# A change to a kernel

A Trainium2 kernel in raw Bass. Each change is traced through the code before it is run; then its result is given, and at the end why.

## The inputs

From the reference program:

~~~python
kernel_name = 'mk_macaron_d1_jaxref_r8_110c62'
~~~

The reference program's inputs, by name, type and shape:

~~~text
L0_attn_hidden_states: float32 [1, 2048, 128]
L0_attn_Wq: float32 [128, 128]
L0_attn_Wk: float32 [128, 128]
L0_attn_Wv: float32 [128, 128]
L0_attn_Wg: float32 [128, 128]
L0_attn_Wo: float32 [128, 128]
L0_attn_sk_w1: float32 [128, 16]
L0_attn_sk_w2: float32 [16, 256]
L0_attn_sk_b2: float32 [256]
L0_attn_sv_w1: float32 [128, 16]
L0_attn_sv_w2: float32 [16, 256]
L0_attn_sv_b2: float32 [256]
L0_attn_gnorm_w: float32 [32]
L0_ffn_shared_gate: float32 [256, 128]
L0_ffn_shared_up: float32 [256, 128]
L0_ffn_shared_down: float32 [128, 256]
L0_ffn_gate_w: float32 [8, 128, 256]
L0_ffn_up_w: float32 [8, 128, 256]
L0_ffn_down_w: float32 [8, 256, 128]
L0_ffn_router_w: float32 [8, 128]
L0_ffn_routing_bias: float32 [8]
~~~

## The kernel

This version passes the check below. Parts that the changes do not touch are left out, as marked.

~~~python
from contextlib import ExitStack
import numpy as np
import concourse.bass as bass
from concourse import mybir
ALU = mybir.AluOpType
ACT = mybir.ActivationFunctionType
F32 = mybir.dt.float32
F16 = mybir.dt.float16
BF16 = mybir.dt.bfloat16
U32 = mybir.dt.uint32
AX_X = mybir.AxisListType.X
P = 128
T = 2048
D = 128
NC = T // P
GT = 4
NG = NC // GT
GW = GT * P
ER = 8
E = ER + 1
I = 256
IH = I // P
EW = 3 * I
H = 4
DK = D // H
M = 64
LOW = 16
HM = H * M
EPS = 1e-5
CLAMP = 32.0
SLOT_ROWS = 6 * LOW + 2
STACK = 3 * DK
STACK_AT = H * STACK + 2 * DK
XS = 64.0
WS = 64.0
HS = 16.0
WF = 3
SPF = NG * E
FIRST = ([(0, g) for g in range(NG)] + [(e, g) for e in range(1, E) for g in (0, 1)]
         + [(e, 2) for e in range(1, E)] + [(e, 3) for e in range(1, E)])
LAST = [max(s for s in range(SPF) if FIRST[s][1] == g) for g in range(NG)]
PREP = [IH * LAST[0] + 6, IH * LAST[0] + 16, IH * LAST[2] + 6]
RING = 4
BY_POOL = 2
C_ID = 0
C_TRI = C_ID + P
C_REST = C_TRI + P
C_LOW = C_REST + P
C_PART = C_LOW + 1
C_HEAD = C_PART + 1
C_IOTA = C_HEAD + H
C_COS = C_IOTA + ER
C_SIN = C_COS + NC * DK // 2
C_END = C_SIN + NC * DK // 2
def by_vector(f, g):
    return 2 if f == 2 or (f, g) in ((0, 0), (1, NG - 1)) else 0
# ... lines 57 to 73 left out
def macaron_kernel(nc, x_in, consts, w_ffn, w_router, router_bias, w_qkvg, w_low, w_slots, w_out, gnorm, out):
    x_d = x_in.rearrange("(g c p) d -> g p c d", p=P, c=GT)
    out_d = out.rearrange("(g c p) d -> g p c d", p=P, c=GT)
    with ExitStack() as ctx:
        def sb(name, shape, dt=F32):
            return ctx.enter_context(nc.sbuf_tensor(name, shape, dt))
        def sem(name):
            return ctx.enter_context(nc.semaphore(name))
# ... lines 82 to 166 left out
        bank = [ctx.enter_context(nc.psum_tensor(f"bank{b}", [P, 512], F32)) for b in range(8)]
# ... lines 168 to 171 left out
        v_ps, g_ps = [bank[6]] * 3 + [bank[1]], [bank[7]] * 4
        state_ps, sum_ps, qk_ps, slots_ps, s_ps, c_ps, vturn_ps, oturn_ps = bank
        q_t_ps = slots_ps[:, 0:P]
        ksum_ps = sum_ps[:, 0:HM]
        qk_t_ps = qk_ps[:, :].bitcast(F16)
        logit_ps, o_ps = s_ps[:, 0:HM], c_ps[:, 0:P]
        vslot_t_ps, proj_ps = vturn_ps[:, 0:HM], vturn_ps[:, HM:2 * HM]
        o_t_ps, y_ps, p_t_ps = oturn_ps[:, 0:P], oturn_ps[:, P:2 * P], oturn_ps[:, HM:2 * HM]
        def stacked(q_block, k_block):
            at, step = q_block * DK, STACK_AT + (k_block - q_block) * DK
            return qk_parts[:, at:at + 2 * step].rearrange("p (a r) -> p a r", a=2)[:, :, 0:H * STACK].rearrange(
                "p a (h r) -> p a h r", h=H)[:, :, :, 0:DK]
# ... lines 184 to 202 left out
        names = ("low_turned low_hi_done low_lo_done v_projected v_copied g_projected gate_silu gate_ready "
                 "projected slots_done clip_done slots_exp rope_parts qk_done "
                 "qk_hi_done qk_lo_done qk_turned qk_t_copied q_t_copied "
                 "s_done vslot_turned vslot_copied sums_done s_mask_done raw_copied state_copied logits_done sums_ln sums_guess "
                 "sums_prod sums_inv sums_added back_done "
                 "blocks_set v_summed "
                 "logit_scaled min_done prob_done prob_summed pinv_done p_turned p_scaled "
                 "a_done a_mask_done o_done o1_done sq_done ss_done o_var_done orstd_done o2_done o3_done o_turned o_copied y_done y_added")
        S = {n: sem(n) for n in names.split()}
# ... lines 212 to 239 left out
        def _(act):
            act.dma_start(wf[:, 0, :], w_ffn[0]).then_inc(experts_loaded[0], 16)
            def split_router():
                act.wait_ge(router_loaded, 32)
                act.activation(wr_hi[:, :], wr[:, :], ACT.Copy, scale=WS).then_inc(wr_hi_done, 1)
            def split_shared():
                act.wait_ge(experts_loaded[0], 16)
                act.activation(w_hi[:, 0, :], wf[:, 0, :], ACT.Copy, scale=WS).then_inc(whi0_done, 1)
            def split_expert(e):
                act.wait_ge(experts_loaded[e], 16)
                act.activation(w_hi[:, e, :], wf[:, e % WF, :], ACT.Copy, scale=WS).then_inc(ehi_done, 1)
            def apply(k, g, first=0, end=None):
                act.wait_ge(shift_done, NG * k + g + 1)
                if NG * k + g >= 2:
                    act.wait_ge(xt_turned, NG * k + g - 1)
                last = GT - by_vector(k, g) if k or g == 0 else GT - BY_POOL
                for c in range(first, last if end is None else end):
                    i = act.activation(xn[:, g % 2, c, :], x[:, g * GT + c, :], ACT.Identity,
                                       bias=shift[:, g, c:c + 1], scale=rstd[:, g, c:c + 1])
                if end is None or end == last:
                    i.then_inc(xn_done, 1)
            def high(k, g):
# ... lines 262 to 282 left out
            def half(s, slot, ih):
                gate_half(s, ih)
                high_half(s, slot, ih)
            def scores(f):
                act.wait_ge(z_done, f + 1)
                act.activation(score[:, :, :], score_z[:, :, :], ACT.Sigmoid).then_inc(score_done, 1)
                act.preload_act_table(ACT.Silu)
# ... lines 290 to 295 left out
            def value_copy(g):
                act.wait_ge(S["v_projected"], g + 1)
                act.activation(v_all[:, g * GT:(g + 1) * GT, :], v_ps[g][:, :].rearrange("p (c d) -> p c d", d=D), ACT.Copy,
                               scale=1.0 / (XS * WS)).then_inc(S["v_copied"], 1)
            def gate_silu(g):
                act.wait_ge(S["g_projected"], g + 1)
                act.activation(gate_raw[:, g * GT:(g + 1) * GT, :], g_ps[g][:, :].rearrange("p (c d) -> p c d", d=D), ACT.Silu,
                               scale=1.0 / (XS * WS)).then_inc(S["gate_silu"], 1)
            def first_ffn():
# ... lines 305 to 321 left out
                for u in range(2 * IH, IH * SPF):
                    gate_half(u // IH, u % IH)
                    high_half((u - 1) // IH, (u - 1) // IH % NG, (u - 1) % IH)
                    if u % 4 == 0 and 4 <= u <= 4 * (E - 1):
                        split_expert(u // 4)
                    if u == 5:
                        scores(0)
                    for g in range(NG - 1):
                        if u == PREP[g] + 3:
                            apply(1, g, 0, 2)
                        elif u == PREP[g] + 4:
                            apply(1, g, 2, GT)
                        elif u == PREP[g] + 6:
                            high(1, g)
                        elif u == PREP[g] + 9:
                            low_copy(g)
                        elif u == PREP[g] + 10:
                            value_copy(g)
                        elif u == PREP[g] + 12:
                            gate_silu(g)
                high_half(SPF - 1, NG - 1, 1)
            def second_ffn():
                with act.Fori(1, E) as e:
                    for g in range(NG):
                        s = SPF + NG * e + g
                        gate_half(s, 0)
                        high_half(s - 1, (g - 1) % NG, 1)
                        gate_half(s, 1)
                        high_half(s, g, 0)
                high_half(IH * SPF - 1, NG - 1, 1)
            def slots_exponent(c, p, n):
                act.wait_ge(S["clip_done"], c + 1)
                if n >= 2:
                    act.wait_ge(S["back_done"], c - 1)
                    act.wait_ge(S["sums_added"], c - 1)
                act.activation(slots[:, p, :], clipped[:, p, :], ACT.Exp, scale=1.0 / WS).then_inc(S["slots_exp"], 1)
            def qk_high(c, p, n):
                act.wait_ge(S["qk_done"], c + 1)
                if n >= 1:
                    act.wait_ge(S["qk_turned"], c)
                act.activation(stacked(0, 0), qk[:, p, :].rearrange("p (a h d) -> p a h d", a=2, h=H), ACT.Copy)
                act.activation(stacked(1, 2), qk[:, p, :].rearrange("p (a h d) -> p a h d", a=2, h=H), ACT.Copy).then_inc(S["qk_hi_done"], 1)
            def copy_qk_parts(c, p, n):
                act.wait_ge(S["qk_turned"], c + 1)
                if n >= 2:
                    act.wait_ge(S["s_done"], c - 1)
                act.activation(qk_t[0:STACK, p, :, :], qk_t_ps[0:STACK, :].rearrange("p (a t) -> p a t", a=2 * H), ACT.Copy).then_inc(S["qk_t_copied"], 1)
            def copy_q(c, p, n):
                act.wait_ge(S["qk_turned"], c + 1)
                act.activation(q_t[:, p, :], q_t_ps, ACT.Copy).then_inc(S["q_t_copied"], 1)
            def sums_log(c, p, n):
                act.wait_ge(S["sums_done"], c + 1)
                if n >= 1:
                    act.wait_ge(S["sums_inv"], c)
                act.activation(slot_ln[:, 0:HM], ksum_ps, ACT.Ln)
                act.wait_ge(S["v_summed"], c + 1)
                act.activation(slot_ln[:, HM:2 * HM], v_sums[:, p, :, :].rearrange("p a t -> p (a t)"), ACT.Ln).then_inc(S["sums_ln"], 1)
            def sums_first_inverse(c, p, n):
                act.wait_ge(S["sums_ln"], c + 1)
                act.activation(slot_i0[:, :], slot_ln[:, :], ACT.Exp, scale=-1.0).then_inc(S["sums_guess"], 1)
            def copy_value_slots(c, p, n):
                act.wait_ge(S["vslot_turned"], c + 1)
                act.wait_ge(S["v_summed"], c + 1)
                if n >= 2:
                    act.wait_ge(S["a_done"], c - 1)
                for j in range(2):
                    rows = slice(j * M, (j + 1) * M)
                    i = act.activation(vslot_t[rows, p, :, j, :], vslot_t_ps[rows, :].rearrange("p (a b) -> p a b", a=2), ACT.Copy)
                i.then_inc(S["vslot_copied"], 1)
            def copy_state(c, p, n):
                if n >= 1:
                    act.wait_ge(S["back_done"], c)
                    if n >= 2:
                        act.wait_ge(S["state_copied"], c - 1)
                    act.activation(state_raw[:, :], state_ps[:, 0:HM + 4 * DK], ACT.Copy).then_inc(S["raw_copied"], 1)
            def soft_exp(c, p, n):
                act.wait_ge(S["min_done"], c + 1)
                if n >= 1:
                    act.wait_ge(S["p_turned"], c)
                    act.wait_ge(S["prob_summed"], c)
                for h in range(H):
                    hs = slice(h * M, (h + 1) * M)
                    i = act.activation(prob[:, hs], logit[:, hs], ACT.Exp, scale=-1.0, bias=logit_min[:, h:h + 1])
                i.then_inc(S["prob_done"], 1)
            def o_square(c, p, n):
                act.wait_ge(S["o1_done"], c + 1)
                if n >= 1:
                    act.wait_ge(S["ss_done"], c)
                act.activation(o_sq[:, :], o1[:, :], ACT.Square).then_inc(S["sq_done"], 1)
            def copy_o(c, p, n):
                act.wait_ge(S["o_turned"], c + 1)
                if n >= 1:
                    act.wait_ge(S["y_done"], c)
                act.activation(o_t[:, :], o_t_ps, ACT.Copy).then_inc(S["o_copied"], 1)
            def attn_step(i, n):
                front, mid, last, end = stages(i, n)
                if mid:
                    sums_log(*mid)
                if mid:
                    sums_first_inverse(*mid)
                if front:
                    qk_high(*front)
                if front:
                    copy_state(*front)
                if front:
                    slots_exponent(*front)
                if n == 1:
                    act.preload_act_table(ACT.Silu)
                    gate_silu(3)
                    act.preload_act_table_set("natural_log_exp_and_others")
                if end:
                    copy_o(*end)
                if front:
                    copy_qk_parts(*front)
                if front:
                    copy_value_slots(*front)
                if mid:
                    soft_exp(*mid)
                if last:
                    o_square(*last)
                if front:
                    copy_q(*front)
            act.preload_act_table(ACT.Silu)
            first_ffn()
            gate_silu(2)
            act.preload_act_table_set("natural_log_exp_and_others")
            zero = stages(0, 0)[0]
            qk_high(*zero)
            slots_exponent(*zero)
            apply(1, 3)
            copy_qk_parts(*zero)
            copy_value_slots(*zero)
            high(1, 3)
            copy_q(*zero)
            low_copy(3)
            value_copy(3)
            attention(act, attn_step)
            act.preload_act_table(ACT.Silu)
            fifteen, out14, out15 = stages(NC + 1, NC + 1)[2], stages(NC + 1, NC + 1)[3], stages(NC + 2, NC + 2)[3]
            apply(2, 0)
            copy_o(*out14)
            high(2, 0)
            o_square(*fifteen)
            apply(2, 1)
            copy_o(*out15)
            half(SPF + 0, 0, 0)
            high(2, 1)
            half(SPF + 0, 0, 1)
            apply(2, 2)
            half(SPF + 1, 1, 0)
            high(2, 2)
            apply(2, 3)
            half(SPF + 1, 1, 1)
            high(2, 3)
            half(SPF + 2, 2, 0)
            half(SPF + 2, 2, 1)
            act.preload_act_table(ACT.Sigmoid)
            scores(1)
            half(SPF + 3, 3, 0)
            gate_half(SPF + 3, 1)
            second_ffn()
        @block.gpsimd
        def _(pool):
            def root(dst, src, n):
                if n:
                    pool.wait_ge(rstd_done, n)
                nc.gpsimd.tensor_scalar(var_e[:, 0:dst.shape[1]], src, EPS, None, ALU.add).then_inc(var_done, 1)
                pool.wait_ge(var_done, n + 1)
                nc.gpsimd.tensor_tensor(dst, var_e[:, 0:dst.shape[1]], power[:, 0:dst.shape[1]], ALU.pow).then_inc(rstd_done, 1)
            def tokens(f, first, end):
                for g in range(first, end):
                    pool.wait_ge(mv_done, NG * f + g + 1)
                    if f and g == 0:
                        pool.wait_ge(xn_done, NG * f)
                    root(rstd[:, g, :], mv[:, g, :, 1], NG * f + g)
                    pool.wait_ge(rstd_done, NG * f + g + 1)
                    nc.gpsimd.tensor_tensor(shift[:, g, :], mv[:, g, :, 0], rstd[:, g, :], ALU.mult).then_inc(product_done, 1)
                    pool.wait_ge(product_done, NG * f + g + 1)
                    nc.gpsimd.tensor_tensor(shift[:, g, :], zeros[:, :], shift[:, g, :], ALU.subtract).then_inc(shift_done, 1)
            def apply(g):
                pool.wait_ge(shift_done, g + 1)
                if g >= 2:
                    pool.wait_ge(xt_turned, g - 1)
                for c in range(GT - BY_POOL, GT):
                    i = nc.gpsimd.tensor_scalar(xn[:, g % 2, c, :], x[:, g * GT + c, :], rstd[:, g, c:c + 1], shift[:, g, c:c + 1],
                                                ALU.mult, ALU.add)
                i.then_inc(xn_pool_done, 1)
            def rest_of(s, slot, ih):
                pool.wait_ge(hhi_done, IH * s + ih + 1)
                nc.gpsimd.tensor_tensor(h_lo[:, slot, ih, :], h32[:, (IH * slot + ih) % RING, :], h_hi[:, slot, ih, :],
                                        ALU.subtract).then_inc(hlo_done, 1)
# ... lines 513 to 518 left out
            def route_weights(f):
                pool.wait_ge(route_step, 8 * f + 7)
                if f:
                    pool.wait_ge(added, 2 * SPF)
                nc.gpsimd.tensor_tensor(wts[:, :, 1:E], pick[:, 0, :, :], pick[:, 1, :, :], ALU.add).then_inc(route_step, 1)
            def root_o(c, p, n):
                pool.wait_ge(S["o_var_done"], c + 1)
                if n >= 1:
                    pool.wait_ge(S["o3_done"], c)
                nc.gpsimd.tensor_tensor(o_rstd[:, :], o_var[:, :], power[:, 0:H], ALU.pow).then_inc(S["orstd_done"], 1)
            def scale_low(scaled):
                pool.wait_ge(attn_loaded, 16 * 9)
                nc.gpsimd.tensor_scalar(scaled, wlow[:, :].unsqueeze(1).broadcast_to([P, 3, 2 * LOW]), WS, None,
                                        ALU.mult).then_inc(wscaled, 1)
            def scale_qkvg(scaled):
                pool.wait_ge(wlo_done, 1)
                nc.gpsimd.tensor_scalar(scaled, wqkvg[:, :], WS, None, ALU.mult).then_inc(wscaled, 1)
            def split_high(hi, scaled, n):
                pool.wait_ge(wscaled, n + 1)
                nc.gpsimd.tensor_copy(hi, scaled).then_inc(whi_done, 1)
            def split_low(lo, scaled, hi, n):
                pool.wait_ge(whi_done, n + 1)
                nc.gpsimd.tensor_tensor(lo, scaled, hi, ALU.subtract).then_inc(wlo_done, 1)
            rows = slice(0, SLOT_ROWS)
            def scale_slots():
                pool.wait_ge(wlo_done, 2)
                nc.gpsimd.tensor_scalar(wsc[rows, :], wslots[rows, :], WS, None, ALU.mult).then_inc(wscaled, 1)
            def slots_part():
                pool.wait_ge(whi_done, 3)
                pool.wait_ge(consts_loaded, 16)
                nc.gpsimd.tensor_scalar(wslots[rows, :], wslots_hi[rows, :], cst[rows, C_PART:C_PART + 1], None, ALU.mult)
            def slots_low():
                nc.gpsimd.tensor_scalar(wsc[rows, :], wsc[rows, :], cst[rows, C_LOW:C_LOW + 1], None,
                                        ALU.mult).then_inc(wscaled, 1)
            def slots_stack():
                pool.wait_ge(wscaled, 4)
                nc.gpsimd.tensor_tensor(wslots_st[rows, :], wsc[rows, :], wslots[rows, :], ALU.add).then_inc(wlo_done, 1)
# ... lines 556 to 572 left out
            def ident_half():
                pool.wait_ge(ident_loaded, 16)
                nc.gpsimd.tensor_copy(ident16[:, :], ident).then_inc(ones_set, 1)
            def gates_of(g):
                pool.wait_ge(S["gate_silu"], g + 1)
                for c in range(g * GT, (g + 1) * GT):
                    i = nc.gpsimd.tensor_tensor(gates[:, c, :], gate_raw[:, c, :], gn[:, :], ALU.mult)
                i.then_inc(S["gate_ready"], 1)
# ... lines 581 to 652 left out
            def qk_low(c, p, n):
                pool.wait_ge(S["qk_hi_done"], c + 1)
                pool.wait_ge(S["qk_done"], c + 1)
                nc.gpsimd.tensor_tensor(stacked(2, 1), qk[:, p, :].rearrange("p (a h d) -> p a h d", a=2, h=H),
                                        stacked(0, 0), ALU.subtract).then_inc(S["qk_lo_done"], 1)
            def gate_o(c, p, n):
                pool.wait_ge(S["o1_done"], c + 1)
                if n >= 1:
                    pool.wait_ge(S["o3_done"], c)
                nc.gpsimd.tensor_tensor(o2[:, :], o1[:, :], gates[:, c, :], ALU.mult).then_inc(S["o2_done"], 1)
            def attn_step(i, n):
                front, mid, last, end = stages(i, n)
                if front:
                    rope_add(*front)
# ... lines 667 to 672 left out
                if n == 1:
                    gates_of(3)
                    pool.wait_ge(S["gate_ready"], NG)
                if last:
                    gate_o(*last)
            def before():
                tokens(2, 0, 1)
# ... lines 680 to 683 left out
            tokens(1, 3, NG)
            zero = stages(0, 0)[0]
            rope_add(*zero)
            qk_low(*zero)
            gates_of(2)
            attention(pool, attn_step, before)
# ... lines 690 to 697 left out
        def _(dve):
            def split_router():
                dve.wait_ge(wr_hi_done, 1)
                nc.vector.scalar_tensor_tensor(wr_lo[:, :], wr[:, :], WS, wr_hi[:, :], ALU.mult, ALU.subtract).then_inc(wr_split, 1)
            def split_shared():
                dve.wait_ge(whi0_done, 1)
                nc.vector.scalar_tensor_tensor(w_lo[:, 0, :], wf[:, 0, :], WS, w_hi[:, 0, :], ALU.mult, ALU.subtract).then_inc(wlo0_done, 1)
            def split_expert(e):
                dve.wait_ge(ehi_done, e)
                nc.vector.scalar_tensor_tensor(w_lo[:, e, :], wf[:, e % WF, :], WS, w_hi[:, e, :], ALU.mult, ALU.subtract).then_inc(elo_done, 1)
# ... lines 708 to 724 left out
            def moments(f, g):
                spread(f, g, 0, GT)
                gather(f, g)
            def apply(f, g):
                dve.wait_ge(rstd_done, NG * f + g + 1)
                if NG * f + g >= 2:
                    dve.wait_ge(xt_turned, NG * f + g - 1)
                for c in range(GT - by_vector(f, g), GT):
                    i = nc.vector.tensor_scalar(xn[:, g % 2, c, :], x[:, g * GT + c, :], mv[:, g, c, 0:1], rstd[:, g, c:c + 1],
                                                ALU.subtract, ALU.mult)
                i.then_inc(xn_last_done, 1)
            def low_part(f, g):
                dve.wait_ge(xt_hi_done, NG * f + g + 1)
                nc.vector.scalar_tensor_tensor(xt_lo[:, g * GW:(g + 1) * GW], xt_ps[f][g][:, :], XS,
                                               xt_hi[:, g * GW:(g + 1) * GW], ALU.mult,
                                               ALU.subtract).then_inc(xt_lo_done, 1)
# ... lines 741 to 746 left out
            def routed(f, n):
                dve.wait_ge(route_step, 8 * f + n)
            def route_best(f):
                dve.wait_ge(score_done, f + 1)
                for c in range(NC):
                    i = nc.vector.max(top[:, c, :], score[:, c, :])
                i.then_inc(route_step, 1)
# ... lines 754 to 759 left out
            def route_sum(f):
                routed(f, 2)
                nc.vector.tensor_copy(top_af[:, :, :], top_at[:, :, 0:2])
                nc.vector.tensor_tensor(top_sum[:, :], top[:, :, 0], top[:, :, 1], ALU.add).then_inc(route_step, 1)
            def route_inverse(f):
                routed(f, 3)
                nc.vector.reciprocal(top_inv[:, :], top_sum[:, :]).then_inc(route_step, 1)
            def route_share(f):
                routed(f, 4)
                nc.vector.scalar_tensor_tensor(share[:, :, :], top[:, :, 0:2], 0.5 / (WS * HS),
                                               top_inv[:, :].unsqueeze(2).broadcast_to([P, NC, 2]), ALU.mult,
                                               ALU.mult).then_inc(route_step, 1)
# ... lines 772 to 795 left out
            def low_rest(g):
                dve.wait_ge(S["low_hi_done"], g + 1)
                rows = slice(4 * LOW, 6 * LOW)
                nc.vector.scalar_tensor_tensor(low_st[rows, g * GW:(g + 1) * GW], low_ps[g][rows, :], 1.0 / (XS * WS),
                                               low_st[rows, g * GW:(g + 1) * GW], ALU.mult,
                                               ALU.subtract).then_inc(S["low_lo_done"], 1)
# ... lines 802 to 840 left out
                    for g in range(NG - 1):
                        if u == PREP[g]:
                            spread(1, g, 0, 2)
                        elif u == PREP[g] + 1:
                            spread(1, g, 2, GT)
                            gather(1, g)
                        elif u == PREP[g] + 7:
                            low_part(1, g)
                        elif u == PREP[g] + 10:
                            low_rest(g)
                for s in (SPF - 2, SPF - 1):
                    for j in range(2):
                        add_half(s, *FIRST[s], j)
            def second_step(s, e, g, e2):
                for ih in range(IH):
                    hidden(s, g, ih)
                    add_half(s - 2, e if g >= 2 else e2, (g - 2) % NG, ih)
            def second_ffn():
                second_step(SPF + NG, 1, 0, 0)
                route_sum(1)
                route_inverse(1)
                second_step(SPF + NG + 1, 1, 1, 0)
                route_share(1)
                route_pick(1)
                routed(1, 8)
                for g in range(2, NG):
                    second_step(SPF + NG + g, 1, g, 0)
                with dve.Fori(2, E) as e:
                    for g in range(NG):
                        second_step(SPF + NG * e + g, e, g, e - 1)
                for g in (NG - 2, NG - 1):
                    for j in range(2):
                        add_half(SPF + NG * (E - 1) + g, E - 1, g, j)
            def rope_multiply(c, p, n):
                if n >= 1:
                    dve.wait_ge(S["qk_done"], c)
                dve.wait_ge(S["projected"], c + 1)
                half = DK // 2
                src = proj_ps.rearrange("p (a b j) -> p a b j", b=2, j=half)
                dst = rope_s[:, :].rearrange("p (a b j) -> p a b j", b=2, j=half)
                cos = cst[:, bass.ds(C_COS + c * half, half)]
                sin = cst[:, bass.ds(C_SIN + c * half, half)]
                nc.vector.tensor_tensor(rope_c[:, :].rearrange("p (a j) -> p a j", j=half),
                                        proj_ps.rearrange("p (a j) -> p a j", j=half),
                                        cos.unsqueeze(1).broadcast_to([P, 4 * H, half]), ALU.mult)
                nc.vector.tensor_tensor(dst[:, :, 0, :], src[:, :, 1, :],
                                        sin.unsqueeze(1).broadcast_to([P, 2 * H, half]), ALU.mult)
                nc.vector.tensor_tensor(dst[:, :, 1, :], src[:, :, 0, :],
                                        sin.unsqueeze(1).broadcast_to([P, 2 * H, half]), ALU.mult).then_inc(S["rope_parts"], 1)
            def clip_slots(c, p, n):
                dve.wait_ge(S["slots_done"], c + 1)
                if n >= 2:
                    dve.wait_ge(S["slots_exp"], c - 1)
                nc.vector.tensor_scalar(clipped[:, p, :], slots_ps[:, :], CLAMP * WS, -CLAMP * WS, ALU.min,
                                        ALU.max).then_inc(S["clip_done"], 1)
            def mask_s(c, p, n):
                dve.wait_ge(S["s_done"], c + 1)
                if n >= 2:
                    dve.wait_ge(S["logits_done"], c - 1)
                nc.vector.tensor_tensor(s_masked[:, p, :, :], s_ps[:, :].rearrange("p (h t) -> p h t", h=H),
                                        tri.unsqueeze(1).broadcast_to([P, H, P]), ALU.mult).then_inc(S["s_mask_done"], 1)
            def value_sums(c, p, n):
                dve.wait_ge(S["vslot_turned"], c + 1)
                if n >= 2:
                    dve.wait_ge(S["sums_prod"], c - 1)
                if n >= 1:
                    dve.wait_ge(S["v_summed"], c)
                for a in range(2):
                    i = nc.vector.tensor_tensor_scan(v_sums[:, p, a, :], ones32[:, :], vslot_t_ps[:, a * P:(a + 1) * P],
                                                     v_sums[:, 1 - p, a, P - 1:P], ALU.mult, ALU.add)
                i.then_inc(S["v_summed"], 1)
            def sums_product(c, p, n):
                dve.wait_ge(S["sums_guess"], c + 1)
                if n >= 1:
                    dve.wait_ge(S["sums_inv"], c)
                nc.vector.tensor_tensor(slot_zi[:, 0:HM], ksum_ps, slot_i0[:, 0:HM], ALU.mult)
                nc.vector.tensor_tensor(slot_zi[:, HM:2 * HM], v_sums[:, p, :, :].rearrange("p a t -> p (a t)"), slot_i0[:, HM:2 * HM],
                                        ALU.mult).then_inc(S["sums_prod"], 1)
            def sums_inverse(c, p, n):
                dve.wait_ge(S["sums_prod"], c + 1)
                nc.vector.scalar_tensor_tensor(slot_inv[:, p, :], slot_zi[:, :], 2.0, slot_i0[:, :], ALU.subtract,
                                               ALU.mult).then_inc(S["sums_inv"], 1)
            def soft_scale(c, p, n):
                dve.wait_ge(S["logits_done"], c + 1)
                dve.wait_ge(S["sums_inv"], c + 1)
                if n >= 1:
                    dve.wait_ge(S["prob_done"], c)
                nc.vector.scalar_tensor_tensor(logit[:, :], logit_ps, DK ** -0.5, slot_inv[:, p, 0:HM], ALU.mult,
                                               ALU.mult).then_inc(S["logit_scaled"], 1)
            def soft_min(c, p, n):
                dve.wait_ge(S["logit_scaled"], c + 1)
                lv = logit[:, :].rearrange("p (h m) -> p h m", h=H)
                nc.vector.tensor_reduce(logit_min[:, :], lv, AX_X, ALU.min).then_inc(S["min_done"], 1)
            def prob_scale(c, p, n):
                dve.wait_ge(S["p_turned"], c + 1)
                dve.wait_ge(S["sums_inv"], c + 1)
                if n >= 2:
                    dve.wait_ge(S["o_done"], c - 1)
                nc.vector.scalar_tensor_tensor(p_t[:, p, :, :].rearrange("p a t -> p (a t)"), p_t_ps, -1.0, slot_inv[:, p, HM:2 * HM],
                                               ALU.mult, ALU.mult).then_inc(S["p_scaled"], 1)
            def prob_total(c, p, n):
                dve.wait_ge(S["prob_done"], c + 1)
                nc.vector.reduce_sum(prob_sum[:, :], prob[:, :].rearrange("p (h m) -> p h m", h=H), AX_X).then_inc(S["prob_summed"], 1)
            def prob_invert(c, p, n):
                dve.wait_ge(S["prob_summed"], c + 1)
                if n >= 2:
                    dve.wait_ge(S["o1_done"], c - 1)
                nc.vector.reciprocal(prob_inv[:, p, :], prob_sum[:, :]).then_inc(S["pinv_done"], 1)
            def mask_a(c, p, n):
                dve.wait_ge(S["a_done"], c + 1)
                if n >= 1:
                    dve.wait_ge(S["o_done"], c)
                nc.vector.tensor_tensor(a_masked[:, :, :], c_ps[:, :].rearrange("p (h t) -> p h t", h=H),
                                        tri.unsqueeze(1).broadcast_to([P, H, P]), ALU.mult).then_inc(S["a_mask_done"], 1)
            def norm_shares(c, p, n):
                dve.wait_ge(S["o_done"], c + 1)
                dve.wait_ge(S["pinv_done"], c + 1)
                if n >= 1:
                    dve.wait_ge(S["o2_done"], c)
                    dve.wait_ge(S["sq_done"], c)
                nc.vector.tensor_tensor(o1[:, :].rearrange("p (h d) -> p h d", h=H), o_ps.rearrange("p (h d) -> p h d", h=H),
                                        prob_inv[:, p, :].unsqueeze(2).broadcast_to([P, H, DK]), ALU.mult).then_inc(S["o1_done"], 1)
            def norm_squares(c, p, n):
                dve.wait_ge(S["sq_done"], c + 1)
                nc.vector.reduce_sum(o_ss[:, :], o_sq[:, :].rearrange("p (h d) -> p h d", h=H), AX_X).then_inc(S["ss_done"], 1)
            def norm_variance(c, p, n):
                dve.wait_ge(S["ss_done"], c + 1)
                if n >= 1:
                    dve.wait_ge(S["orstd_done"], c)
                nc.vector.tensor_scalar(o_var[:, :], o_ss[:, :], DK * EPS, None, ALU.add).then_inc(S["o_var_done"], 1)
            def norm_apply(c, p, n):
                dve.wait_ge(S["orstd_done"], c + 1)
                dve.wait_ge(S["o2_done"], c + 1)
                if n >= 1:
                    dve.wait_ge(S["o_turned"], c)
                nc.vector.scalar_tensor_tensor(o3[:, :].rearrange("p (h d) -> p h d", h=H), o2[:, :].rearrange("p (h d) -> p h d", h=H),
                                               DK ** 0.5, o_rstd[:, :].unsqueeze(2).broadcast_to([P, H, DK]), ALU.mult,
                                               ALU.mult).then_inc(S["o3_done"], 1)
            def add_y(c, p, n):
                dve.wait_ge(S["y_done"], c + 1)
                nc.vector.tensor_tensor(x[:, c, :], y_ps, x[:, c, :], ALU.add).then_inc(S["y_added"], 1)
            def attn_step(i, n):
                front, mid, last, end = stages(i, n)
                if front:
                    rope_multiply(*front)
                if end:
                    norm_squares(*end)
                if last:
                    prob_total(*last)
                if last:
                    prob_scale(*last)
                if end:
                    norm_variance(*end)
                if front:
                    clip_slots(*front)
                if last:
                    prob_invert(*last)
                if mid:
                    sums_product(*mid)
                if end:
                    norm_apply(*end)
                if mid:
                    sums_inverse(*mid)
                if last:
                    mask_a(*last)
                if mid:
                    soft_scale(*mid)
                if front:
                    value_sums(*front)
                if end:
                    add_y(*end)
                if mid:
                    soft_min(*mid)
                if last:
                    norm_shares(*last)
                if front:
                    mask_s(*front)
            def before():
                moments(2, 0)
            nc.vector.memset(zero16[:, :], 0.0).then_inc(zeros_set, 1)
            nc.vector.memset(wts[:, :, 0:1], 0.5 / (WS * HS)).then_inc(shared_set, 1)
            first_ffn()
            zero = stages(0, 0)[0]
            moments(1, 3)
            clip_slots(*zero)
            rope_multiply(*zero)
            apply(1, 3)
            value_sums(*zero)
            low_part(1, 3)
            mask_s(*zero)
            low_rest(3)
            attention(dve, attn_step, before)
            fifteen, out14, out15 = stages(NC + 1, NC + 1)[2], stages(NC + 1, NC + 1)[3], stages(NC + 2, NC + 2)[3]
            norm_squares(*out14)
            prob_total(*fifteen)
            prob_scale(*fifteen)
            norm_variance(*out14)
            prob_invert(*fifteen)
            apply(2, 0)
            norm_apply(*out14)
            mask_a(*fifteen)
            moments(2, 1)
            add_y(*out14)
            low_part(2, 0)
            norm_shares(*fifteen)
            norm_squares(*out15)
            norm_variance(*out15)
            moments(2, 2)
            apply(2, 1)
            norm_apply(*out15)
            add_y(*out15)
            moments(2, 3)
            hidden(SPF, 0, 0)
            low_part(2, 1)
            apply(2, 2)
            hidden(SPF, 0, 1)
            hidden(SPF + 1, 1, 0)
            apply(2, 3)
            low_part(2, 2)
            hidden(SPF + 1, 1, 1)
            low_part(2, 3)
            add_half(SPF, 0, 0, 0)
            hidden(SPF + 2, 2, 0)
            add_half(SPF, 0, 0, 1)
            hidden(SPF + 2, 2, 1)
            route_z(1)
            add_half(SPF + 1, 0, 1, 0)
            hidden(SPF + 3, 3, 0)
            route_best(1)
            add_half(SPF + 1, 0, 1, 1)
            hidden(SPF + 3, 3, 1)
            route_which(1)
            second_ffn()
        @block.tensor
        def _(pe):
            mm = nc.tensor.matmul
            def turn(k, g):
                n = NG * k + g
                pe.wait_ge(xn_done, n + 1)
                if k == 0 and g:
                    pe.wait_ge(xn_pool_done, g)
                elif by_vector(k, g):
                    pe.wait_ge(xn_last_done, g + 3 if k == 2 else k + 1)
                if k == 2 and g == 0:
                    pe.wait_ge(S["v_summed"], NC)
                    pe.wait_ge(S["vslot_copied"], NC)
                elif k == 2 and g == 3:
                    pe.wait_ge(S["y_added"], NC)
                elif k:
                    pe.wait_ge(xt_lo_done, n)
                    if g == 0:
                        pe.wait_ge(z_done, 1)
                    elif g < 3:
                        pe.wait_ge(S["v_copied"], g)
                    else:
                        pe.wait_ge(added, 2 * SPF)
                elif g >= 2:
                    pe.wait_ge(xt_lo_done, n - 1)
                for c in range(GT):
                    i = nc.tensor.transpose(xt_ps[k][g][:, c * P:(c + 1) * P], xn[:, g % 2, c, :], ident)
                i.then_inc(xt_turned, 1)
# ... lines 1102 to 1113 left out
            def wcols(parts, e, at, n):
                return parts[:, e, at:at + n]
# ... lines 1116 to 1174 left out
            def second_ffn():
# ... lines 1176 to 1181 left out
                for g in (NG - 2, NG - 1):
                    for j in range(2):
                        down_half(SPF + NG * (E - 1) + g, g, E - 1, j)
            def keep_busy(ps, count):
                for _ in range(count):
                    mm(ps[:, 0:HM + 4 * DK], zero16[:, 0:P], zero16[:, :], start=True, stop=True)
            def three(dst, a, b, signal):
                mm(dst, a[0], b[0], start=True, stop=False)
                mm(dst, a[0], b[1], start=False, stop=False)
                mm(dst, a[1], b[0], start=False, stop=True).then_inc(signal, 1)
            def low_project(g):
                ts = slice(g * GW, (g + 1) * GW)
                pe.wait_ge(xt_lo_done, NG + g + 1)
                if g == 0:
                    pe.wait_ge(wlo_done, 2)
                else:
                    pe.wait_ge(S["gate_silu"], g)
                three(low_ps[g], (wlow_hi[:, :, :], wlow_lo[:, :, :]), (xt_hi[:, ts], xt_lo[:, ts]), S["low_turned"])
# ... lines 1200 to 1207 left out
            def value_project(g):
                if g == 3:
                    pe.wait_ge(hmul_done, IH * SPF)
                token_project(g, v_ps[g], 2 * D, S["v_projected"])
            def gate_project(g):
                pe.wait_ge(S["low_lo_done"], g + 1)
                token_project(g, g_ps[g], 3 * D, S["g_projected"])
            def project(c, p, n):
                if n >= 1:
                    pe.wait_ge(S["v_summed"], c)
                    pe.wait_ge(S["vslot_copied"], c)
                else:
                    pe.wait_ge(S["v_copied"], NG - 1)
                three(proj_ps, (xt_hi[:, bass.ds(c * P, P)], xt_lo[:, bass.ds(c * P, P)]),
                      (wqkvg_hi[:, 0:2 * D], wqkvg_lo[:, 0:2 * D]), S["projected"])
            def slot_logits(c, p, n):
# ... lines 1224 to 1230 left out
                mm(slots_ps[:, :], low_st[0:SLOT_ROWS, bass.ds(c * P, P)], wslots_st[0:SLOT_ROWS, :], start=True,
                   stop=True).then_inc(S["slots_done"], 1)
            def turn_qk(c, p, n):
                pe.wait_ge(S["qk_lo_done"], c + 1)
                pe.wait_ge(S["clip_done"], c + 1)
                if n >= 1:
                    pe.wait_ge(S["qk_t_copied"], c)
                nc.tensor.transpose(q_t_ps, qk[:, p, 0:D], ident)
                for a in range(2):
                    for h in range(H):
                        at = a * STACK_AT + h * STACK
                        i = nc.tensor.transpose(qk_t_ps[0:STACK, (a * H + h) * P:(a * H + h + 1) * P], qk_parts[:, at:at + STACK], ident16[:, :])
                i.then_inc(S["qk_turned"], 1)
            def scores(c, p, n):
                pe.wait_ge(S["qk_t_copied"], c + 1)
                if n >= 1:
                    pe.wait_ge(S["logit_scaled"], c)
                else:
                    pe.wait_ge(added, 2 * SPF)
                for h in range(H):
                    i = mm(s_ps[:, h * P:(h + 1) * P], qk_t[0:STACK, p, H + h, :], qk_t[0:STACK, p, h, :], start=True, stop=True)
                i.then_inc(S["s_done"], 1)
            def turn_v(c, p, n):
                pe.wait_ge(S["slots_exp"], c + 1)
                pe.wait_ge(S["rope_parts"], c + 1)
                for a in range(2):
                    i = nc.tensor.transpose(vslot_t_ps[:, a * P:(a + 1) * P], slots[:, p, HM + a * P:HM + (a + 1) * P], ident)
                i.then_inc(S["vslot_turned"], 1)
            def running_sums(c, p, n):
                pe.wait_ge(S["slots_exp"], c + 1)
                if n == 0:
                    pe.wait_ge(S["v_copied"], NG)
                mm(ksum_ps, tri, slots[:, p, 0:HM], start=(n == 0), stop=True, skip_group_check=True).then_inc(S["sums_done"], 1)
# ... lines 1264 to 1269 left out
            def logits_of_chunk(c, p, n):
                pe.wait_ge(S["s_mask_done"], c + 1)
                for h in range(H):
                    hs = slice(h * M, (h + 1) * M)
                    i = mm(logit_ps[:, hs], s_masked[:, p, h, :], slots[:, p, hs], start=(n == 0), stop=True, skip_group_check=True)
                i.then_inc(S["logits_done"], 1)
            def add_sums(c, p, n):
                pe.wait_ge(S["sums_prod"], c + 1)
                mm(ksum_ps, rest, slots[:, p, 0:HM], start=False, stop=True, skip_group_check=True).then_inc(S["sums_added"], 1)
            def add_state(c, p, n):
                if n >= 1:
                    pe.wait_ge(S["raw_copied"], c)
                mm(state_ps[:, 0:HM], qk[:, p, D:2 * D], slots[:, p, 0:HM], start=False, stop=True, skip_group_check=True)
                for a in range(2):
                    i = mm(state_ps[:, HM + a * 2 * DK:HM + (a + 1) * 2 * DK], slots[:, p, HM + a * P:HM + (a + 1) * P],
                           v_all[:, c, a * 2 * DK:(a + 1) * 2 * DK], start=False, stop=True, skip_group_check=True)
                i.then_inc(S["back_done"], 1)
            def turn_p(c, p, n):
                pe.wait_ge(S["prob_done"], c + 1)
                if n >= 1:
                    pe.wait_ge(S["p_scaled"], c)
                else:
                    pe.wait_ge(S["gate_silu"], NG)
                if n >= 2:
                    pe.wait_ge(S["y_added"], c - 1)
                for a in range(2):
                    i = nc.tensor.transpose(p_t_ps[:, a * P:(a + 1) * P], prob[:, a * P:(a + 1) * P], ident)
                i.then_inc(S["p_turned"], 1)
            def weights_a(c, p, n):
                pe.wait_ge(S["p_scaled"], c + 1)
                pe.wait_ge(S["vslot_copied"], c + 1)
                if n >= 1:
                    pe.wait_ge(S["o1_done"], c)
                for a in range(2):
                    for j in range(2):
                        i = mm(c_ps[:, (2 * a + j) * P:(2 * a + j + 1) * P], vslot_t[:, p, a, j, :], p_t[:, p, a, :], start=True, stop=True)
                i.then_inc(S["a_done"], 1)
            def outputs(c, p, n):
                pe.wait_ge(S["a_mask_done"], c + 1)
                for h in range(H):
                    hs = slice(h * DK, (h + 1) * DK)
                    if n >= 1 and h % 2 == 0:
                        pair = slice(h * DK, (h + 2) * DK)
                        mm(o_ps[:, pair], p_t[:, p, h // 2, :], state[:, p, HM + h * DK:HM + (h + 2) * DK],
                           start=True, stop=True, skip_group_check=True)
                    i = mm(o_ps[:, hs], a_masked[:, h, :], v_all[:, c, hs], start=(n == 0), stop=True, skip_group_check=True)
                i.then_inc(S["o_done"], 1)
            def turn_o(c, p, n):
                pe.wait_ge(S["o3_done"], c + 1)
                if n >= 1:
                    pe.wait_ge(S["y_added"], c)
                if n + 1 < NC:
                    pe.wait_ge(S["p_scaled"], c + 2)
                nc.tensor.transpose(o_t_ps, o3[:, :], ident).then_inc(S["o_turned"], 1)
            def out_proj(c, p, n):
                pe.wait_ge(S["o_copied"], c + 1)
                mm(y_ps, o_t[:, :], wo[:, :], start=True, stop=True).then_inc(S["y_done"], 1)
            def attn_step(i, n):
                front, mid, last, end = stages(i, n)
                if front:
                    project(*front)
                if mid:
                    running_sums(*mid)
                if last:
                    turn_p(*last)
                if mid:
                    add_state(*mid)
                if front:
                    slot_logits(*front)
                keep_busy(c_ps, BUSY.get((n, "slot_logits"), 0))
                if mid:
                    logits_of_earlier(*mid)
                if mid:
                    logits_of_chunk(*mid)
                keep_busy(c_ps, BUSY.get((n, "logits_of_chunk"), 0))
                if last:
                    weights_a(*last)
                if mid:
                    add_sums(*mid)
                keep_busy(c_ps, BUSY.get((n, "add_sums"), 0))
                if end:
                    turn_o(*end)
                if front:
                    turn_v(*front)
                keep_busy(c_ps, BUSY.get((n, "turn_v"), 0))
                if front:
                    turn_qk(*front)
                keep_busy(c_ps, BUSY.get((n, "turn_qk"), 0))
                if end:
                    out_proj(*end)
                if last:
                    outputs(*last)
                if front:
                    scores(*front)
                keep_busy(c_ps, BUSY.get((n, "scores"), 0))
            pe.wait_ge(zeros_set, 1)
            keep_busy(bank[0], 20)
            pe.wait_ge(ident_loaded, 16)
            first_ffn()
            pe.wait_ge(hmul_done, IH * SPF)
            mm(state_ps[:, 0:HM + 4 * DK], zero16[:, 0:P], zero16[:, :], start=True, stop=True, skip_group_check=True)
            pe.wait_ge(consts_loaded, 16)
            pe.wait_ge(ones_set, 3)
            zero = stages(0, 0)[0]
            project(*zero)
            slot_logits(*zero)
            keep_busy(qk_ps, 6)
            turn_v(*zero)
            turn_qk(*zero)
            keep_busy(sum_ps, 4)
            turn(1, 3)
            scores(*zero)
            low_project(3)
            value_project(3)
            gate_project(3)
            attention(pe, attn_step)
            fifteen, out14, out15 = stages(NC + 1, NC + 1)[2], stages(NC + 1, NC + 1)[3], stages(NC + 2, NC + 2)[3]
            turn_p(*fifteen)
            weights_a(*fifteen)
            turn(2, 0)
            turn_o(*out14)
            out_proj(*out14)
            outputs(*fifteen)
            unit(SPF, 0, 0, 0, NG * 2 + 1)
            unit(SPF, 0, 0, 1)
            turn_o(*out15)
            turn(2, 1)
            out_proj(*out15)
            unit(SPF + 1, 0, 1, 0, NG * 2 + 2)
            turn(2, 2)
            unit(SPF + 1, 0, 1, 1)
            down_half(SPF, 0, 0, 0)
            turn(2, 3)
            unit(SPF + 2, 0, 2, 0, NG * 2 + 3)
            down_half(SPF, 0, 0, 1)
            unit(SPF + 2, 0, 2, 1)
            down_half(SPF + 1, 1, 0, 0)
            for g in range(NG):
                router(1, g)
            unit(SPF + 3, 0, 3, 0, NG * 2 + 4)
            down_half(SPF + 1, 1, 0, 1)
            unit(SPF + 3, 0, 3, 1)
            second_ffn()
BUSY = {(1, "add_sums"): 5, (1, "logits_of_chunk"): 5, (1, "slot_logits"): 6, (1, "turn_qk"): 5}
def stages(i, n):
    return [(i - late, (n - late) % 2, n - late) if 0 <= n - late < NC else None
            for late in range(4)]
def attention(eng, step, before=None):
    for i in range(1, 4):
        step(i, i)
    with eng.Fori(2, NC // 2) as k:
        step(2 * k, 4)
        step(2 * k + 1, 5)
    if before:
        before()
    step(NC, NC)
def kernel(**inputs):
    import numpy as _np
    import concourse.bacc as _bacc
    from concourse import mybir as _mybir
    from concourse.bass_utils import run_bass_kernel_spmd as _run
    a = {k.replace("L0_", ""): _np.asarray(v) for k, v in inputs.items()}
    gate = _np.concatenate([a["ffn_shared_gate"].T[None], a["ffn_gate_w"]])
    up = _np.concatenate([a["ffn_shared_up"].T[None], a["ffn_up_w"]])
    down = _np.concatenate([a["ffn_shared_down"].T[None], a["ffn_down_w"]])
    down = down.reshape(E, IH, P, D).transpose(0, 2, 1, 3).reshape(E, P, IH * D)
    slots = _np.zeros((P, 2 * HM), _np.float32)
    slots[0:LOW, 0:HM] = a["attn_sk_w2"]
    slots[LOW:2 * LOW, HM:] = a["attn_sv_w2"]
    slots[2 * LOW, 0:HM] = a["attn_sk_b2"]
    slots[2 * LOW, HM:] = a["attn_sv_b2"]
    arrays = {
        "x": a["attn_hidden_states"].reshape(T, D),
        "consts": constants(),
# ... lines 1444 to 1450 left out
        "gnorm": _np.broadcast_to(_np.tile(a["attn_gnorm_w"], H), (P, D)),
# ... lines 1452 to 1454 left out
    args = [nc.dram_tensor(k, v.shape, _mybir.dt.from_np(v.dtype), kind="ExternalInput").ap() for k, v in arrays.items()]
    args.append(nc.dram_tensor("out_dram", (T, D), _mybir.dt.float32, kind="ExternalOutput").ap())
# ... lines 1457 to 1460 left out
~~~

## The check

Each version is built for the chip and then run in the instruction-level simulator with its race detector on. The run must end, and the outputs must be finite and agree with the reference within bounds. A version can fail by a data race, a semaphore race, a deadlock, NaN or inf, wrong values, a read of memory that it has not written, or a refusal by the build. The simulator fills memory that was never written with NaN and refuses most reads of bytes that still belong to an earlier tile.

## Change 1, to the kernel above

~~~diff
--- before.py
+++ after.py
@@ -381,7 +381,6 @@
                 act.activation(slot_i0[:, :], slot_ln[:, :], ACT.Exp, scale=-1.0).then_inc(S["sums_guess"], 1)
             def copy_value_slots(c, p, n):
                 act.wait_ge(S["vslot_turned"], c + 1)
-                act.wait_ge(S["v_summed"], c + 1)
                 if n >= 2:
                     act.wait_ge(S["a_done"], c - 1)
                 for j in range(2):
@@ -429,12 +428,12 @@
                     act.preload_act_table(ACT.Silu)
                     gate_silu(3)
                     act.preload_act_table_set("natural_log_exp_and_others")
+                if front:
+                    copy_value_slots(*front)
+                if front:
+                    copy_qk_parts(*front)
                 if end:
                     copy_o(*end)
-                if front:
-                    copy_qk_parts(*front)
-                if front:
-                    copy_value_slots(*front)
                 if mid:
                     soft_exp(*mid)
                 if last:
@@ -900,7 +899,7 @@
                 nc.vector.tensor_tensor(s_masked[:, p, :, :], s_ps[:, :].rearrange("p (h t) -> p h t", h=H),
                                         tri.unsqueeze(1).broadcast_to([P, H, P]), ALU.mult).then_inc(S["s_mask_done"], 1)
             def value_sums(c, p, n):
-                dve.wait_ge(S["vslot_turned"], c + 1)
+                dve.wait_ge(S["vslot_copied"], c + 1)
                 if n >= 2:
                     dve.wait_ge(S["sums_prod"], c - 1)
                 if n >= 1:
@@ -983,12 +982,14 @@
                 front, mid, last, end = stages(i, n)
                 if front:
                     rope_multiply(*front)
-                if end:
-                    norm_squares(*end)
+                if mid:
+                    mask_s(*mid)
                 if last:
                     prob_total(*last)
                 if last:
                     prob_scale(*last)
+                if end:
+                    norm_squares(*end)
                 if end:
                     norm_variance(*end)
                 if front:
@@ -1013,8 +1014,6 @@
                     soft_min(*mid)
                 if last:
                     norm_shares(*last)
-                if front:
-                    mask_s(*front)
             def before():
                 moments(2, 0)
             nc.vector.memset(zero16[:, :], 0.0).then_inc(zeros_set, 1)
@@ -1027,7 +1026,6 @@
             apply(1, 3)
             value_sums(*zero)
             low_part(1, 3)
-            mask_s(*zero)
             low_rest(3)
             attention(dve, attn_step, before)
             fifteen, out14, out15 = stages(NC + 1, NC + 1)[2], stages(NC + 1, NC + 1)[3], stages(NC + 2, NC + 2)[3]
@@ -1329,6 +1327,8 @@
                 if front:
                     project(*front)
                 if mid:
+                    scores(*mid)
+                if mid:
                     running_sums(*mid)
                 if last:
                     turn_p(*last)
@@ -1344,23 +1344,20 @@
                 keep_busy(c_ps, BUSY.get((n, "logits_of_chunk"), 0))
                 if last:
                     weights_a(*last)
+                if front:
+                    turn_v(*front)
+                if front:
+                    turn_qk(*front)
+                keep_busy(c_ps, BUSY.get((n, "turn_qk"), 0))
                 if mid:
                     add_sums(*mid)
                 keep_busy(c_ps, BUSY.get((n, "add_sums"), 0))
                 if end:
                     turn_o(*end)
-                if front:
-                    turn_v(*front)
-                keep_busy(c_ps, BUSY.get((n, "turn_v"), 0))
-                if front:
-                    turn_qk(*front)
-                keep_busy(c_ps, BUSY.get((n, "turn_qk"), 0))
+                if last:
+                    outputs(*last)
                 if end:
                     out_proj(*end)
-                if last:
-                    outputs(*last)
-                if front:
-                    scores(*front)
                 keep_busy(c_ps, BUSY.get((n, "scores"), 0))
             pe.wait_ge(zeros_set, 1)
             keep_busy(bank[0], 20)
@@ -1378,7 +1375,6 @@
             turn_qk(*zero)
             keep_busy(sum_ps, 4)
             turn(1, 3)
-            scores(*zero)
             low_project(3)
             value_project(3)
             gate_project(3)
~~~

### Trace

Step 1, the hunks in order.
- ACT `copy_value_slots` loses `wait_ge(S["v_summed"], c + 1)`. It reads `vslot_t_ps` (bank 6) and writes `vslot_t`.
- ACT `attn_step` becomes copy_value_slots, copy_qk_parts, copy_o.
- DVE `value_sums` waits on `vslot_copied` instead of `vslot_turned`.
- DVE `attn_step`: `mask_s(*mid)` goes second, `norm_squares(*end)` follows prob_scale, and the tail `mask_s(*front)` goes.
- DVE prologue: `mask_s(*zero)` goes.
- PE `attn_step`: `scores(*mid)` follows project. turn_v and turn_qk precede add_sums. outputs precedes out_proj. The "turn_v" keep_busy goes (BUSY has no such key).
- PE prologue: `scores(*zero)` goes.

Step 2, bank 6. Can ACT and DVE now read it together? The PSUM page of the Trainium skill counts read against read in one bank and quadrant as a collision. For chunk c, turn_v signals `vslot_turned`, both ACT copies run, and the second raises `vslot_copied` to c+1. ScalarE is strict FIFO, so both reads are over. Only then does `dve.wait_ge(S["vslot_copied"], c + 1)` release the scans. The other DVE reader, rope_multiply(c), finished before turn_v through `pe.wait_ge(S["rope_parts"], c + 1)`. The next PE write, project(c+1), waits for v_summed ≥ c+1 and vslot_copied ≥ c+1. The order is merely reversed.

Step 3, v_sums. With the ACT wait gone, does anything read v_sums too soon? sums_log keeps its own `act.wait_ge(S["v_summed"], c + 1)`. Reuse of slot p is held by `sums_prod >= c - 1`, and the carried column by `v_summed >= c`.

Step 4, coverage of scores and mask_s. `stages(1,1)` gives mid (0,0,0), so step 1 handles chunk 0. The loop runs 2k=4, 5, ... 14, 15 after steps 1, 2, 3, with mid one behind. `stages(16,16)` gives front None and mid (15,1,15). All sixteen chunks appear once on both engines, with parity c%2.

Step 5, bank 4. At step 1, scores(0) waits for qk_t_copied ≥ 1 (ACT prologue) and `added >= 2*SPF`; turn(1,3) already waited for the latter. At step 8, scores(7) waits for logit_scaled ≥ 7, which is soft_scale(6) in DVE step 7, so the old logits have been read. mask_s(7) waits s_done ≥ 8. logits_of_chunk(7) waits s_mask_done ≥ 8 before writing `logit_ps`. logits_of_earlier is left out and writes the same columns first. Its waits cannot be read here. In the old order too, mask_s(7) was DVE's last item of the previous step and the printed PE waits before logits_of_earlier(7) did not cover it, so the need for its own guard is not new. Its relative order after scores(7) is unchanged.

Step 6, does the prologue move expose bank 4 to something else? Between the old and new places PE runs low_project(3), value_project(3) into bank 1, gate_project(3) into bank 7 and project(1) into bank 6. The definition of `low_ps` is unseen. low_project(3) finishes through gate_project's `low_lo_done >= 4`, so its bank has been read by both engines before scores(0), whichever it is.

Step 7, buffers tied to the delayed scores. copy_qk_parts(c) writes `qk_t[..., p]` after s_done ≥ c-1. At c=2 that means scores(0), issued in step 1; at c=9 it means scores(7), in step 8. scores(8) in step 9 reads the other parity. Storing into `s_masked[:, p]` waits logits_done ≥ c-1: mask_s(7) needs chunk 5, finished in step 7. Neither wait needs work of a later step.

Step 8, slots. add_sums now follows turn_qk. slots_exponent(c) waits back_done and sums_added ≥ c-1. logits_of_chunk(c-2) also reads that slot and still precedes add_sums(c-2) on PE, whose matmuls complete in program order. turn_v(c-2) came a step earlier still. For bank 1, add_sums waits sums_prod, which follows sums_log through sums_guess. The next running_sums comes after add_sums in order.

Step 9, bank 3 and bank 2. turn_qk(c) writes q_t_ps after clip_done ≥ c+1, and qk_t_ps after qk_t_copied ≥ c. copy_q(c) stays last on ACT. slot_logits comes before turn_qk in both versions; its waits are left out, and the order of that pair is as it was.

Step 10, bank 5. weights_a(last) waits o1_done of the previous chunk; mask_a reads; outputs waits `a_mask_done`; norm_shares waits o_done. Moving outputs ahead of out_proj changes none of this. The n=1 keep_busy calls run when last is None, before any weights_a, and chunk 0's first weights_a is in step 2.

Step 11, bank 7. turn_o(c) waits p_scaled ≥ c+2, so DVE has left p_t_ps. copy_o reads, then out_proj writes, then add_y reads. turn_p(c) waits y_added ≥ c-1: in step 8 (last = 6) that is 5, meaning add_y(4), finished in DVE step 7 where end = 4. No pair overlaps.

Step 12, a cycle within step 8 (front 8, mid 7, last 6, end 5)? PE project(8) needs step 7 values, then scores(7), running_sums(7), and turn_p(6) with prob_done from step 7. DVE: rope_multiply(8), mask_s(7), prob_total(6), prob_scale(6), norm_squares(5) on sq_done from step 7, clip_slots(8) on PE slot_logits. ACT: sums_log(7) on sums_done, copy_state(8) on back_done from add_state(7), slots_exponent(8) on clip_done. PE weights_a(6) uses p_scaled; turn_v(8) uses slots_exp and rope_parts. ACT copy_value_slots(8) needs vslot_turned 9 and a_done ≥ 7, which weights_a(6) supplies before turn_v. turn_qk(8) needs Pool's qk_low, then ACT copy_qk_parts.

Step 13, the rest of that step. DVE sums_product(7), norm_apply(5), mask_a(6) and soft_scale(7) need nothing behind value_sums(8), which needs only the ACT copy. turn_o(5) needs norm_apply(5), which needs Pool's orstd_done, and copy_o(5) follows. outputs(6) needs mask_a(6), already ahead of add_y in DVE. out_proj(5) needs copy_o(5); then add_y(5), soft_min(7), ACT soft_exp(7), DVE norm_shares(6), ACT o_square(6). This is acyclic. Pool's middle lines, with root_o and mask_state, are left out. turn_qk and turn_o both preceded outputs already, so a Pool wait on o_done meets the same constraints; turn_qk is no longer behind turn_o, while turn_o is now behind turn_qk, which needs only qk_low and clip_done.

Step 14, prologue. ACT copy_qk_parts(0) and copy_value_slots(0) need turn_qk(0) and turn_v(0), both before turn(1,3) on PE. DVE does apply(1,3), then waits vslot_copied ≥ 1. ACT's apply(1,3) needs shift_done from Pool's `tokens(1, 3, NG)`, fed by DVE moments(1,3) beforehand. It closes. In the tail, turn(2,0) still waits v_summed and vslot_copied at NC.

Step 15, weighing. No fault was found. The riskiest new access is ACT's read of bank 6 without v_summed, closed by `dve.wait_ge(S["vslot_copied"], c + 1)`. Next is scores(mid) over old logits, closed by `pe.wait_ge(S["logit_scaled"], c)`. The residue is the unseen waits of logits_of_earlier and of Pool. The forecast is a pass.

Verdict before the run: it passes the check (chance of passing: 87 in 100).

### Result

The version passed the check. It also gave the right result on a Trainium2 chip.

## Why change 1 passed

A near version failed with a data race:

~~~text
PsumBankConflict: PSUM bank conflict (core 0): Activation READ(bank6) and the earlier DVE READ(bank6) both use PSUM bank 6, partitions 0-31, and nothing orders them: the earlier instruction is DVE instruction #351 and engine Activation is only synchronized with DVE instructions through #347.
[cut]
~~~

From that version to this one:

~~~diff
--- before.py
+++ after.py
@@ -900,5 +900,5 @@
                                         tri.unsqueeze(1).broadcast_to([P, H, P]), ALU.mult).then_inc(S["s_mask_done"], 1)
             def value_sums(c, p, n):
-                dve.wait_ge(S["vslot_turned"], c + 1)
+                dve.wait_ge(S["vslot_copied"], c + 1)
                 if n >= 2:
                     dve.wait_ge(S["sums_prod"], c - 1)
~~~

The change removes `act.wait_ge(S["v_summed"], c + 1)` from `copy_value_slots`. That wait had kept ScalarE out of `vslot_t_ps` in bank 6 until the DVE scans had read it. The new version reverses the order: `value_sums` now opens with `dve.wait_ge(S["vslot_copied"], c + 1)`, and the second ACT copy raises that semaphore through `i.then_inc(S["vslot_copied"], 1)`. The ACT queue is in order, so both copies are over before a scan reads the bank. PE `project` waits for both `v_summed` and `vslot_copied` before it overwrites the bank.

The near version differs only in that line: it waits on `vslot_turned`. One turn_v signal then releases both readers, with nothing between them. Its message says so: an Activation READ and an earlier DVE READ both use bank 6, partitions 0-31, with ACT synchronized only through DVE #347 and not #351. The pair is likely an ACT copy and a `value_sums` scan. The rule comes from the message and from the Trainium skill's PSUM page, which counts two reads by different engines in one bank and quadrant as a collision.

The delayed `scores(*mid)` is kept off unread logits in bank 4 by `pe.wait_ge(S["logit_scaled"], c)`.

The trace in hindsight. The forecast was right, and step 2 decided it: it named the reversed order in bank 6 and the `vslot_copied` wait that closes it.

Step 7 is false in one place: "mask_s(7) needs chunk 5, finished in step 7". The wait is logits_done ≥ 6, and chunk 5 is mid in step 6, so its logits finish in step 6. The conclusion stands. Step 13 says that turn_qk "needs only qk_low and clip_done"; it also waits for `qk_t_copied` ≥ c. For chunk 8 that is copy_qk_parts(7) of step 7, so no cycle follows.

Step 5 left the waits of `logits_of_earlier` open, and step 13 those of the left-out Pool lines. Step 6 worked without the definition of `low_ps`. The pass and the right result on the chip show no failure from these in the runs made.

To carry over. When a change drops the wait that orders two engines' reads of one PSUM bank, check that the other reader now waits on the first one's completion, since a shared producer signal orders neither, and that the bank's next writer waits for both.
